# A change to a kernel

A Trainium2 kernel in raw Bass. Each change is traced through the code before it is run; then its result is given, and at the end why.

## The inputs

The reference program's inputs, by name, type and shape:

~~~text
L0_attn_x: float32 [1, 8192, 512]
L0_attn_W_in: float32 [512, 1536]
L0_attn_b_in: float32 [1536]
L0_attn_short_w: float32 [1536, 3]
L0_attn_short_b: float32 [1536]
L0_attn_W1: float32 [3, 64]
L0_attn_b1: float32 [64]
L0_attn_f1: float32 [64]
L0_attn_W2: float32 [64, 64]
L0_attn_b2: float32 [64]
L0_attn_f2: float32 [64]
L0_attn_W3: float32 [64, 512]
L0_attn_b3: float32 [512]
L0_attn_filter_bias: float32 [512]
L0_attn_W_out: float32 [512, 512]
L0_attn_b_out: float32 [512]
L0_ffn_controller: float32 [512, 32, 4]
L0_ffn_f1: float32 [512, 32, 4, 32]
L0_ffn_bias: float32 [32, 4, 32]
L0_ffn_f2: float32 [32, 4, 32, 512]
~~~

## The kernel

This version passes the check below. Parts that the changes do not touch are left out, as marked.

~~~python
from contextlib import ExitStack
import concourse.bass as bass
import numpy as np
from concourse import mybir
ALU = mybir.AluOpType
ACT = mybir.ActivationFunctionType
AX = mybir.AxisListType
F32 = mybir.dt.float32
F32R = mybir.dt.float32r
ds = bass.ds
P = 128
L = 8192
D = 512
DT = D // P
HID = 64
CH = 512
NCH = L // CH
NB = CH // P
N = 2 * L
N2 = 64
# ... lines 21 to 24 left out
ES = 128
# ... lines 26 to 30 left out
EPS = 1e-5
ONE = 1
class Semaphores:
    def __init__(self, ctx, nc):
        self.ctx, self.nc, self.new = ctx, nc, []
    def __call__(self, name):
        self.new.append(self.ctx.enter_context(self.nc.semaphore(name)))
        return self.new[-1]
    def start(self, nc):
        new, self.new = self.new, []
        with nc.Block() as block:
            def inc(part):
                def _(eng):
                    for made in new[part::5]:
                        eng.sem_clear(made)
                        eng.sem_inc(made, ONE)
                return _
            for part, on in enumerate((block.sync, block.scalar, block.vector, block.tensor, block.gpsimd)):
                on(inc(part))
class Steps:
    def __init__(self, eng, sem, base=0):
        self.eng, self.sem, self.base, self.n = eng, sem, base, 0
# ... lines 53 to 56 left out
def split_high(copy, high, x):
    return copy(high, x)
def split_low(eng, low, x, high):
    return eng.tensor_tensor(low, x, high.bitcast(F32), ALU.subtract)
# ... lines 61 to 64 left out
def pipelined(eng, count, body):
    def step(j, off):
        def at(lag):
            s, use = (off + lag) % 2, j + (off + lag) // 2
            return (s, use) if not isinstance(j, int) or 0 <= 2 * use + s < count else None
        body(at)
    for n in range(-4, 2):
        step(n // 2, n % 2)
    with eng.Fori(1, count // 2 - 2) as j:
        step(j, 0)
# ... lines 75 to 81 stand in the diff
    NS = 4
    with ExitStack() as ctx:
        def sb(name, shape, dt=F32):
            return ctx.enter_context(nc.sbuf_tensor("p_" + name, shape, dt))
# ... lines 86 to 101 stand in the diff
        w1, w2, par = sb("w1", [6, P]), sb("w2", [P, P]), sb("par", [P, 4])
        arg, turns, red = sb("arg", [P, HC]), sb("turns", [P, HC]), sb("red", [P, HC])
        h1, h2 = sb("h1", [P, HC]), sb("h2", [P, HC])
        ht = [sb(f"ht{s}", [P, 2, 2, HID]) for s in range(2)]
        hs = [sb(f"hs{s}", [P, 2 * J, 2, HID]) for s in range(2)]
        pu = [ps(f"pu{s}", [P, CH]) for s in range(3)]
        pv = ps("pv", [P, J, P])
# ... lines 109 to 115 stand in the diff
        v_ok, v_turned, vt_ok, s_ps, sout_ok = (sem(f"p_{n}") for n in ("v_ok", "v_turned", "vt_ok", "s_ps", "sout_ok"))
        arg_ps, arg2_ps, red_ok, red2_ok, h1_ok, h2_ok, f_chain, f_turned, ht_ok, h_ps, hs_ok = (
            sem(f"p_{n}") for n in ("arg_ps", "arg2_ps", "red_ok", "red2_ok", "h1_ok", "h2_ok", "f_chain", "f_turned",
                                    "ht_ok", "h_ps", "hs_ok"))
        pos_in, dft_in, x0_st, hs_st = ([sem(f"p_{n}{s}") for s in range(2)] for n in
# ... lines 121 to 123 left out
        STAGES = 2 * J
# ... lines 125 to 130 stand in the diff
            x0d = S["X0"].rearrange("(k p) t -> k p t", p=P)
            def load_x(g):
                if g:
                    sp.wait_ge(x_high, ONE + g)
                    sp.wait_ge(x_low, ONE + g)
                if g == 0:
                    sp.dma_start(xT[:, :, 0:HC], xs[:, :, 0:HC]).then_inc(x_in, 16)
                else:
                    sp.dma_start(xT[:], xs[:, :, HC + (g - 1) * CH:HC + g * CH]).then_inc(x_in, 16)
# ... lines 140 to 143 left out
            def load_dft(i):
# ... lines 145 to 152 stand in the diff
            sp.dma_start(damp[:], A["damp"]).then_inc(consts, 16)
            sp.dma_start(damp_c[:], A["damp_c"]).then_inc(consts, 16)
            sp.dma_start(ident[:], A["ident"]).then_inc(consts, 16)
            sp.wait_ge(zeroed, ONE + 2)
            for h in range(2):
                sp.dma_start(w1[3 * h:3 * h + 3, h * HID:(h + 1) * HID], A["W1"]).then_inc(f_in, 16)
                sp.dma_start(w2[h * HID:(h + 1) * HID, h * HID:(h + 1) * HID], A["W2"]).then_inc(f_in, 16)
                for j, n in enumerate(("b1", "f1", "b2", "f2")):
                    sp.dma_start(par[h * HID:(h + 1) * HID, j:j + 1],
                                 A[n].rearrange("(p a) -> p a", a=1)).then_inc(f_in, 16)
# ... lines 163 to 169 stand in the diff
                sp.dma_start(x0d[k, :, i * CH:(i + 1) * CH], t[0][m % 2][:]).then_inc(x0_st[m % 2], 16)
            def store_s(n):
                i, j, r = n // STAGES, n % STAGES // 2, n % 2
                sp.wait_ge(sout_ok, ONE + n + 1)
                sp.dma_start(S["SV"][:, r * N2 + i * J + j, :], sout[n % NS][:]).then_inc(s_st[n % NS], 16)
# ... lines 175 to 179 left out
            for i in range(NCH + 1):
                for x in range(W):
# ... lines 182 to 187 left out
                    if x == 0 and i + 2 <= NCH:
                        load_x(i + 2)
                    if x == 3 and 2 <= i + 1 < NCH:
# ... lines 191 to 197 stand in the diff
            for s in range(NS):
                sp.wait_ge(s_st[s], ONE + 16 * NCH * STAGES // NS)
        @block.gpsimd
        def _(pool):
            for g in range(NCH + 1):
                c = slice(0, HC if g == 0 else CH)
                pool.wait_ge(x_high, ONE + g + 1)
                if g >= 2:
                    pool.wait_ge(u_ps, ONE + (g - 1) * W)
                split_low(pool, xT_s[g % 2][1][:, :, c], xT[:, :, c], xT_s[g % 2][0][:, :, c]).then_inc(x_low, 1)
        @block.tensor
        def _(pe):
            def unit(g, x):
                u = g * W + x
                w = x % 3 * DT + x // 3
# ... lines 213 to 218 stand in the diff
                    else:
                        pe.wait_ge(t_ok, ONE + u - W - 2)
                    if u - 3 >= W:
                        m, r = (u - 3 - W) // 3, u % 3
# ... lines 223 to 256 left out
            def filter_turn(i):
                pe.wait_ge(h2_ok, ONE + i + 1)
                pe.wait_ge(ht_ok, ONE + i)
# ... lines 260 to 266 stand in the diff
            pe.wait_ge(f_in, ONE + 16 * NF)
            for i in range(NCH + 1):
                for x in range(W):
                    if i < NCH:
# ... lines 271 to 283 left out
        def _(act):
            def high(g):
# ... lines 286 to 296 left out
            def tap(i, x):
# ... lines 298 to 308 left out
                nc.scalar.activation(t[r][m % 2][:], pu[(W + n) % 3][:], ACT.Identity, bias=tbias[:, w:w + 1],
                                     scale=taps[:, w, 2:3]).then_inc(t_ok, 1)
                if i + 1 < NCH:
                    keep_halo(i + 1, x)
            def keep_vt(m):
# ... lines 314 to 317 left out
                nc.scalar.copy(vt[i % 2][:, :, k * P:(k + 1) * P], pv[:]).then_inc(vt_ok, 1)
            def keep_s(n):
# ... lines 320 to 322 left out
                nc.scalar.copy(sout[n % NS][:], pz[n % 2][:]).then_inc(sout_ok, 1)
            def sine(i, n):
                act.wait_ge((red_ok, red2_ok)[n], ONE + i + 1)
# ... lines 326 to 342 stand in the diff
                        if x == 2:
# ... lines 344 to 355 left out
                if i == NCH:
                    keep_s(NCH * STAGES - 1)
        @block.vector
# ... lines 359 to 367 stand in the diff
            step(dve.tensor_tensor(tsum[:], tsum[:], taps[:, :, 2], ALU.add))
            step(dve.tensor_tensor(tbias[:], bin_[:], tsum[:], ALU.mult))
# ... lines 370 to 376 stand in the diff
            magic = float(1.5 * 2 ** 23)
# ... lines 378 to 397 left out
            def taps_add(i, x):
# ... lines 399 to 401 left out
                T, U, B = t[r][m % 2], pu[(W + n) % 3], halo[i % 2]
# ... lines 403 to 425 left out
            def keep_hs(i):
                dve.wait_ge(h_ps, ONE + i + 1)
                if i >= 2:
                    dve.wait_ge(hs_st[i % 2], ONE + i // 2 * 32)
# ... lines 430 to 435 stand in the diff
                    break
                for x in range(W):
# ... lines 438 to 443 left out
                        angles(i, 1)
# ... lines 445 to 451 stand in the diff
    with ExitStack() as ctx:
        def sb(name, shape, dt=F32):
# ... lines 454 to 464 stand in the diff
        h_b = [sb(f"h_b{s}", [HID + 3, 2, 4 * B], F32R) for s in range(NH)]
# ... lines 466 to 469 left out
        z = [sb(f"z{s}", [P, 2, D]) for s in range(NZ)]
        pv = [ps(f"pv{s}", [P, D]) for s in range(2)]
# ... lines 472 to 480 stand in the diff
        ones_got = [sem(f"q_ones_got{s}") for s in range(NH)]
        turned = [sem(f"q_turned{s}") for s in range(NV)]
        stored = [sem(f"q_stored{s}") for s in range(NZ)]
        sem.start(nc)
        block = ctx.enter_context(nc.Block())
        @block.sync
        def _(sp):
            def load(p):
                s = p % NA
                if p >= NA:
                    sp.wait_ge(v_ps, ONE + 2 * (p - NA) + 2)
                    sp.wait_ge(h_ps, ONE + p - NA + 1)
                sp.dma_start(av[s][:], S["SV"][2 * p:2 * p + 2, 0:2 * N2, :].rearrange("a p c -> p a c")
                             ).then_inc(loaded[s], 16)
                sp.dma_start(ah[s][:], S["SH"][2 * p:2 * p + 2, :, :].rearrange("a p c -> p a c")
                             ).then_inc(loaded[s], 16)
# ... lines 497 to 502 left out
            def turn(p):
# ... lines 504 to 507 left out
                sp.dma_start(v_x[s][0:N2], v[s][N2:2 * N2]).then_inc(turned[s], 16)
                sp.dma_start(v_x[s][N2:2 * N2], v[s][0:N2]).then_inc(turned[s], 16)
            def store(p):
                s = p % NZ
                sp.wait_ge(z_ok, ONE + 2 * p + 2)
# ... lines 513 to 536 stand in the diff
                if 0 <= p + 2 < PAIRS:
                    turn(p + 2)
                if 0 <= p - 1:
# ... lines 540 to 550 stand in the diff
                if a == 0:
                    pe.wait_ge(loaded[s], ONE + (p // NA + 1) * 32)
# ... lines 553 to 579 left out
            def inverse(n):
# ... lines 581 to 583 left out
                pe.matmul(pz[n % 2][:], inv[:, 1 if n else 0, :], y[n % NY][:], start=True, stop=True
                          ).then_inc(z_ps, 1)
            for p in range(-2, PAIRS + 1):
                for a in range(2):
# ... lines 588 to 595 stand in the diff
                    if a == 0 and 0 <= p + 1 < PAIRS:
# ... lines 597 to 607 stand in the diff
                if p >= NV:
                    act.wait_ge(g_used, ONE + 4 * (p - NV) + 4)
                    act.wait_ge(turned[p % NV], ONE + (p // NV) * 32)
                nc.scalar.copy(v[p % NV][:, a, :], pv[a][:]).then_inc(v_ok, 1)
            def keep_h(p):
                act.wait_ge(h_ps, ONE + p + 1)
                if p >= NH:
                    act.wait_ge(g_ps, ONE + 4 * (p - NH) + 4)
                split_high(nc.scalar.copy, h_a[p % NH][:], ph[:]).then_inc(h_high, 1)
            def keep_z(n):
                p, a = n // 2, n % 2
                act.wait_ge(z_ps, ONE + n + 1)
                if p >= NZ:
# ... lines 621 to 626 stand in the diff
                    if 0 <= p - 1:
# ... lines 628 to 640 stand in the diff
                split_low(dve, h_b[s][0:HID], ph[0:HID], h_a[s][0:HID]).then_inc(h_ok, 1)
# ... lines 642 to 658 left out
            for n in range(SLOTS + 1):
                if n < SLOTS:
                    multiply(n)
                if n % 2 == 0 and n // 2 + 1 < PAIRS:
# ... lines 663 to 684 stand in the diff
        res = [sb(f"res{s}", [P, D]) for s in range(NR)]
        gate = [sb(f"gate{s}", [P, DT, P]) for s in range(2)]
        offs = [sb(f"offs{s}", [P, DT, P]) for s in range(2)]
# ... lines 688 to 718 stand in the diff
        def chosen(n):
            if n == TILES + 3:
                return range(UNITS, 2 * UNITS)
# ... lines 722 to 725 left out
        def _(sp):
# ... lines 727 to 729 left out
            td = S["TOOK"].rearrange("(u b p) h e -> u p b (h e)", b=4, p=P)
# ... lines 731 to 743 left out
            def load_x(n):
                s = n % NR
                if n >= NR:
                    sp.wait_ge(x1_st[s], ONE + n // NR * 16)
                    sp.wait_ge(x_turned, ONE + n - NR + 1)
                sp.dma_start(res[s][:], xd[n]).then_inc(x_in[s], 16)
            def store_x1(n):
                sp.wait_ge(out_ok, ONE + n + 1)
                sp.dma_start(x1d[n], res[n % NR][:]).then_inc(x1_st[n % NR], 16)
            def store_unit(u):
                sp.wait_ge(take_ok, ONE + UNITS + u + 1)
                sp.dma_start(S["TAKE"][:, u * 2 * UG * GT:(u + 1) * 2 * UG * GT],
# ... lines 756 to 776 stand in the diff
                    load_x(n + NZ)
                if 0 <= n + 1 and n + 1 + NZ < TILES:
                    load_z(n + 1 + NZ)
                    load_x0(n + 1 + NZ)
                if 0 <= n - 1 < TILES:
                    store_x1(n - 1)
            for u in range(UNITS):
                store_unit(u)
# ... lines 785 to 796 stand in the diff
                    pool.wait_ge(y1_ok, ONE + n - 1)
                pool.tensor_tensor(gate[n % 2][:], x0[n % NZ][:], grow_c[:, :, n:n + 1].to_broadcast([P, DT, P]),
                                   ALU.mult).then_inc(gate_ok, 1)
                pool.wait_ge(x_in[n % NR], ONE + (n // NR + 1) * 16)
# ... lines 801 to 807 stand in the diff
                if n >= 2:
# ... lines 809 to 822 left out
            def turn(n):
# ... lines 824 to 827 left out
                m.then_inc(x_turned, 1)
            def logits(n):
                pe.wait_ge(xT_ok, ONE + n + 1)
                pe.wait_ge(l_ok, ONE + n)
                for k in range(DT):
                    m = pe.matmul(pl[:], ctrl[:, k, :], xT[n % 2][:, k, :], start=(k == 0), stop=(k == DT - 1))
                m.then_inc(l_ps, 1)
# ... lines 835 to 846 stand in the diff
                if 0 <= n - 3 < TILES:
# ... lines 848 to 852 left out
            for v in range(2 * UNITS):
# ... lines 854 to 861 stand in the diff
                    act.wait_ge(y_ok, ONE + n - 1)
                for k in range(DT):
                    m = nc.scalar.activation(offs[n % 2][:, k, :], x0[n % NZ][:, k, :], ACT.Copy,
                                             scale=fbias[:, k:k + 1])
                m.then_inc(offs_ok, 1)
            def root(n):
                act.wait_ge(var_ok, ONE + n + 1)
                nc.scalar.activation(std[n % 2][:], mv[n % 2][:, 1:2], ACT.Sqrt, bias=eps[:]).then_inc(std_ok, 1)
            def finish(n):
                act.wait_ge(norm_ok, ONE + n + 1)
                nc.scalar.activation(res[n % NR][:], res[n % NR][:], ACT.Identity, bias=mv[n % 2][:, 3:4],
                                     scale=mv[n % 2][:, 2:3]).then_inc(out_ok, 1)
            def keep_x(n):
                act.wait_ge(x_turned, ONE + n + 1)
# ... lines 876 to 895 stand in the diff
                if 0 <= n - 3 < TILES:
# ... lines 897 to 905 left out
            for v in range(2 * UNITS):
# ... lines 907 to 913 stand in the diff
                if n >= 2:
                    dve.wait_ge(y_high, ONE + n - 1)
                    dve.wait_ge(y_low, ONE + n - 1)
                dve.tensor_tensor(y[s][:], pc[s][:], grow[:], ALU.mult).then_inc(c_used, 1)
                dve.wait_ge(c_used, ONE + n + 1)
                dve.wait_ge(gate_ok, ONE + n + 1)
                dve.tensor_tensor(y[s][:], y[s][:], gate[s][:], ALU.mult).then_inc(y1_ok, 1)
# ... lines 921 to 923 left out
            def scale(n):
# ... lines 925 to 929 left out
            def moments(n):
# ... lines 931 to 937 left out
                if n >= 2:
                    dve.wait_ge(out_ok, ONE + n - 1)
                dve.bn_aggr(mv[n % 2][:, 0:2], stats[n % 2][:]).then_inc(var_ok, 1)
            def low_y(n):
                dve.wait_ge(y_high, ONE + n + 1)
                if n >= 2:
                    dve.wait_ge(o_ps, ONE + n - 1)
                split_low(dve, y_s[n % 2][1][:], y[n % 2][:], y_s[n % 2][0][:]).then_inc(y_low, 1)
            def keep_logits(n):
# ... lines 947 to 952 stand in the diff
                dve.wait_ge(l_ok, ONE + (half + 1) * HALF)
                dve.tensor_reduce(top[u % 2][:], by_group, AX.X, ALU.max).then_inc(top_ok, 1)
                dve.wait_ge(top_ok, ONE + u + 1)
# ... lines 956 to 963 stand in the diff
                if 0 <= n - 1 < TILES:
                    scale(n - 1)
# ... lines 966 to 969 left out
                if 0 <= n - 3 < TILES:
# ... lines 971 to 976 stand in the diff
    EH = ES // 2
# ... lines 978 to 981 left out
    NO, NI, NR = 3, 2, 4
# ... lines 983 to 991 left out
    with ExitStack() as ctx:
        def sb(name, shape, dt=F32):
            return ctx.enter_context(nc.sbuf_tensor("e_" + name, shape, dt))
        taken = sb("taken", [P, DT * EH * GH])
        bias = sb("bias", [P, Q])
        eps = sb("eps", [P, 1])
# ... lines 998 to 1015 left out
        consts, eps_ok = sem("e_consts"), sem("e_eps_ok")
# ... lines 1017 to 1026 left out
        c_ps, res_ok, stats_ok, var_ok, std_ok, inv_ok, norm_ok, out_ok = (sem(f"e_{n}") for n in (
            "c_ps", "res_ok", "stats_ok", "var_ok", "std_ok", "inv_ok", "norm_ok", "out_ok"))
        sem.start(nc)
        block = ctx.enter_context(nc.Block())
# ... lines 1031 to 1051 left out
        def _(sp):
# ... lines 1053 to 1055 left out
            td = S["TOOK"].rearrange("(n a p) h e -> n h p a e", a=2, p=P)
# ... lines 1057 to 1095 left out
                sp.dma_start(tile, S["I"][4 * m:4 * m + 4].rearrange("g e d -> e g d")).then_inc(late_in[s], 16)
# ... lines 1097 to 1148 left out
        def _(pool):
            nc.gpsimd.memset(eps[:], EPS).then_inc(eps_ok, 1)
        @block.tensor
        def _(pe):
# ... lines 1153 to 1239 left out
        def _(act):
            dst = S["out"].rearrange("a (n p) d -> (a n) p d", p=P)
            act.wait_ge(eps_ok, ONE + 1)
            def root(m):
                act.wait_ge(var_ok, ONE + m + 1)
                nc.scalar.activation(std[m % 2][:], mv[m % 2][:, 1:2], ACT.Sqrt, bias=eps[:]).then_inc(std_ok, 1)
            def finish(m):
                act.wait_ge(norm_ok, ONE + m + 1)
                nc.scalar.activation(res_of(m), res_of(m), ACT.Identity, bias=mv[m % 2][:, 3:4],
                                     scale=mv[m % 2][:, 2:3]).then_inc(out_ok, 1)
                act.wait_ge(out_ok, ONE + m + 1)
                act.dma_start(dst[m], res_of(m)).then_inc(res_st[m % NR] if m < NT0 else late_st[(m - NT0) % NL], 16)
            def close(m):
                if m:
                    finish(m - 1)
                root(m)
            for c in range(STEPS):
                for j in range(PH):
                    keep_tile(act, nc.scalar.copy, c, 2 * j)
                    m = in_dispatch(c, j)
                    if m is not None:
                        close(m)
                for i in range(QH):
                    keep_out(act, nc.scalar.copy, 0, c * QH + i)
                    m = in_layers(c, i)
                    if m is not None:
                        close(m)
            for m in range(NT0, NT):
                close(m)
            finish(NT - 1)
        @block.vector
        def _(dve):
# ... lines 1272 to 1285 left out
            def scale(m):
# ... lines 1287 to 1316 left out
                        normed(m)
# ... lines 1318 to 1328 stand in the diff
    t = (np.arange(L, dtype=f) / f(L - 1)).astype(f)
    ang = (f(2.0 * np.pi) * np.arange(L, dtype=f) / f(L)).astype(f)
    phase = (f(0.0001) * ang).astype(f)
    pos = np.stack([t, np.cos(phase), -np.sin(phase)])[:, ::-1].reshape(3, N1, N2).transpose(0, 2, 1)
# ... lines 1333 to 1335 left out
    J = CH // N1
# ... lines 1337 to 1353 left out
    fwd = np.block([[C, -Sn], [Sn, C]])
    inv = np.block([[C, Sn], [-Sn, C]]) / N2
# ... lines 1356 to 1385 left out
def laid_out(inputs):
# ... lines 1387 to 1392 left out
    before = np.concatenate([np.zeros((1, 2, D), x.dtype), x[:-1, -2:]])
    a["L0_attn_xT"] = np.concatenate([before, x], axis=1).transpose(2, 1, 0).reshape(D, L + 2 * N1)
    a["L0_ffn_controller"] = a["L0_ffn_controller"].reshape(D, 4, Q).transpose(0, 2, 1).reshape(D, ES)
    f1 = a.pop("L0_ffn_f1").reshape(DT, P, 4, Q, EF).transpose(1, 3, 0, 2, 4).reshape(P, Q, 1, D)
    a["L0_ffn_bias"] = a["L0_ffn_bias"].reshape(4, Q, EF).transpose(0, 2, 1).reshape(P, Q)
# ... lines 1398 to 1404 stand in the diff
        A[name.replace("L0_attn_", "").replace("L0_", "")] = ap
    for name, shape in SCRATCH.items():
# ... lines 1407 to 1413 stand in the diff
    nc = bacc.Bacc("TRN2", target_bir_lowering=False, num_devices=1)
    arrays = laid_out(inputs)
    arrays.update(constants())
    build(nc, arrays)
    r = run_bass_kernel_spmd(nc, [{f"in_{name}": a for name, a in arrays.items()}], core_ids=[0])
    return r.results[0]["out_0"]
~~~

## The check

Each version is built for the chip and then run in the instruction-level simulator with its race detector on. The run must end, and the outputs must be finite and agree with the reference within bounds. A version can fail by a data race, a semaphore race, a deadlock, NaN or inf, wrong values, a read of memory that it has not written, or a refusal by the build. The simulator fills memory that was never written with NaN and refuses most reads of bytes that still belong to an earlier tile.

## Change 1, to the kernel above

~~~diff
--- before.py
+++ after.py
@@ -75,7 +75,19 @@
         step(j, 1)
     for n in range(count - 4, count + 1):
         step(n // 2, n % 2)
-def front_phase(nc, sem, A, S):
+def front_tables(ctx, nc):
+    def sb(name, shape, dt=F32):
+        return ctx.enter_context(nc.sbuf_tensor("f_" + name, shape, dt))
+    return {"fwd": sb("fwd", [P, 2, P]), "fwd_h": sb("fwd_h", [P, 2, 4 * N2]), "inv": sb("inv", [P, 2, P]),
+            "w_a": sb("w_a", [P, D], F32R), "w_b": sb("w_b", [HID + 3, D], F32R),
+            "ones": [sb(f"ones_{n}", [P, 4 * N2], F32R) for n in ("high", "low")]}
+def output_tables(ctx, nc):
+    def sb(name, shape, dt=F32):
+        return ctx.enter_context(nc.sbuf_tensor("t_" + name, shape, dt))
+    return {"wout": [sb(f"wout_{n}", [P, DT, D], F32R) for n in ("high", "low")], "ctrl": sb("ctrl", [P, DT, ES]),
+            "ident": sb("ident", [P, P]), "grow": sb("grow", [P, DT, P]), "grow_c": sb("grow_c", [P, DT, N2]),
+            "fbias": sb("fbias", [P, DT]), "bout": sb("bout", [P, D]), "side": sb("side", [P, 2]), "eps": sb("eps", [P, 1])}
+def front_phase(nc, sem, A, S, F):
     J = CH // N1
     W = 3 * DT
     HC = CH // 2
@@ -86,16 +98,19 @@
         def ps(name, shape):
             return ctx.enter_context(nc.psum_tensor("p_" + name, shape, F32))
         ident = sb("ident", [P, P])
-        win = sb("win", [P, DT, 3 * D])
         win_s = [sb(f"win_{n}", [P, DT, 3 * D], F32R) for n in ("high", "low")]
         taps, bin_, sbias = sb("taps", [P, W, 3]), sb("bin", [P, W]), sb("sbias", [P, W])
         tsum, tbias, nbin = sb("tsum", [P, W]), sb("tbias", [P, W]), sb("nbin", [P, W])
         damp, damp_c = sb("damp", [P, DT, CH]), sb("damp_c", [P, DT, NCH])
         xT = sb("xT", [P, DT, CH])
         xT_s = [[sb(f"xT_{n}{s}", [P, DT, CH], F32R) for n in ("high", "low")] for s in range(2)]
-        halo = [sb(f"halo{s}", [P, W, HC]) for s in range(2)]
+        shared = sb("shared", [P, W * HC + 2 * J * D])
+        halo = [sb("halo0", [P, W, HC])[:], shared[:, 0:W * HC].rearrange("p (w c) -> p w c", w=W)]
+        vt = [shared[:, W * HC + s * J * D:W * HC + (s + 1) * J * D].rearrange("p (j d) -> p j d", j=J) for s in range(2)]
+        win = [shared[:, x * DT * P:(x + 1) * DT * P].rearrange("p (k c) -> p k c", k=DT) for x in range(W)]
+        w_raw = [sb(f"w_raw{r}", [P, D]) for r in range(2)]
+        ones = sb("ones", [P, 4 * N2])
         t = [[sb(f"t{r}_{s}", [P, CH]) for s in range(2)] for r in range(3)]
-        vt = [sb(f"vt{s}", [P, J, D]) for s in range(2)]
         dft = [sb(f"dft{s}", [P, J, 2, P]) for s in range(2)]
         sout = [sb(f"sout{s}", [P, D]) for s in range(NS)]
         pos = [sb(f"pos{s}", [6, HC]) for s in range(2)]
@@ -109,7 +124,10 @@
         pz = [ps(f"ps{s}", [P, D]) for s in range(2)]
         pf = ps("pf", [P, 2, HC])
         p_h = ps("p_h", [P, 2 * J, HID])
-        w_in, consts, f_in, zeroed = sem("p_w_in"), sem("p_consts"), sem("p_f_in"), sem("p_zeroed")
+        carried, fw_in, ones_high, ones_st, fw_high = (sem(f"p_{n}") for n in (
+            "carried", "fw_in", "ones_high", "ones_st", "fw_high"))
+        ones_low, fw_low = sem("p_ones_low"), sem("p_fw_low")
+        w_in, consts, f_in, zeroed = [sem(f"p_w_in{x}") for x in range(W)], sem("p_consts"), sem("p_f_in"), sem("p_zeroed")
         w_high, w_low, bias_step, ready = (sem(f"p_{n}") for n in ("w_high", "w_low", "bias_step", "ready"))
         x_in, x_high, x_low = sem("p_x_in"), sem("p_x_high"), sem("p_x_low")
         u_ps, t_ok, halo_ok, chain = (sem(f"p_{n}") for n in ("u_ps", "t_ok", "halo_ok", "chain"))
@@ -125,6 +143,9 @@
         NW, NK, NF = 1, 6, 12
         sem.start(nc)
         block = ctx.enter_context(nc.Block())
+        def at(x):
+            w = x % 3 * DT + x // 3
+            return slice(w * P, (w + 1) * P)
         @block.sync
         def _(sp):
             xs = A["xT"].rearrange("(k p) t -> p k t", p=P)
@@ -145,8 +166,11 @@
                 if i >= 2:
                     sp.wait_ge(h_ps, ONE + i - 1)
                 sp.dma_start(dft[i % 2][:], A["dft1"][:, i * J:(i + 1) * J]).then_inc(dft_in[i % 2], 16)
-            sp.dma_start(win[:], A["W_in"].rearrange("(k p) w -> p k w", p=P)).then_inc(w_in, 16)
+            wd = A["W_in"].rearrange("(k p) w -> p k w", p=P)
             load_x(0)
+            for x in range(W):
+                sp.dma_start(win[x], wd[:, :, at(x)]).then_inc(w_in[x], 16)
+            load_x(1)
             sp.dma_start(taps[:], A["short_w"].rearrange("(w p) k -> p w k", p=P)).then_inc(consts, 16)
             sp.dma_start(bin_[:], A["b_in"]).then_inc(consts, 16)
             sp.dma_start(sbias[:], A["short_b"]).then_inc(consts, 16)
@@ -163,7 +187,15 @@
             for i in range(2):
                 load_pos(i)
                 load_dft(i)
-            load_x(1)
+            sp.dma_start(ones[:], A["ones"]).then_inc(fw_in, 16)
+            for r in range(2):
+                sp.dma_start(w_raw[0][r * HID:(r + 1) * HID, :], A["W3"]).then_inc(fw_in, 16)
+            sp.dma_start(w_raw[1][0:HID, :], A["W3"]).then_inc(fw_in, 16)
+            sp.dma_start(w_raw[1][HID:HID + 3, :], A["b3"].rearrange("(a c) -> a c", a=1).to_broadcast([3, D])
+                         ).then_inc(fw_in, 16)
+            sp.dma_start(F["fwd"][:], A["fwd"]).then_inc(carried, 16)
+            sp.dma_start(F["fwd_h"][:], A["fwd_h"]).then_inc(carried, 16)
+            sp.dma_start(F["inv"][:], A["inv"]).then_inc(carried, 16)
             def store_x0(m):
                 i, k = m // DT, m % DT
                 sp.wait_ge(chain, ONE + m * PER + 4)
@@ -191,7 +223,13 @@
                         load_pos(i + 1)
                     if x == 3 and 2 <= i < NCH:
                         load_dft(i)
+                if i == NCH - 1:
+                    sp.wait_ge(ones_low, ONE + 1)
+                    for n, part in enumerate((0, 0, 1)):
+                        sp.dma_start(S["ONES"][n], F["ones"][part][:].bitcast(F32)).then_inc(ones_st, 16)
             store_h(NCH - 1)
+            sp.wait_ge(carried, ONE + 48)
+            sp.wait_ge(ones_st, ONE + 48)
             for s in range(2):
                 sp.wait_ge(x0_st[s], ONE + 16 * NCH * DT // 2)
                 sp.wait_ge(hs_st[s], ONE + 32 * NCH // 2)
@@ -213,6 +251,8 @@
                 c = slice(0, HC if g == 0 else CH)
                 if x == 0:
                     pe.wait_ge(x_low, ONE + g + 1)
+                if g == 0:
+                    pe.wait_ge(w_low, ONE + x + 1)
                 if u >= 3:
                     if u - 3 < NCH * W:
                         pe.wait_ge(halo_ok, ONE + u - 2)
@@ -260,7 +300,6 @@
                 for b in range(2):
                     o = pe.transpose(pf[:, 1, b * P:(b + 1) * P], h2[:, b * P:(b + 1) * P], ident[:])
                 o.then_inc(f_turned, 1)
-            pe.wait_ge(w_low, ONE + DT)
             for x in range(W):
                 unit(0, x)
             pe.wait_ge(consts, ONE + 16 * NK)
@@ -326,17 +365,26 @@
                 if i:
                     act.wait_ge((arg2_ps, f_turned)[n], ONE + i)
                 nc.scalar.activation((h1, h2)[n][:], red[:], ACT.Sin).then_inc((h1_ok, h2_ok)[n], 1)
-            act.wait_ge(w_in, ONE + 16)
-            for c in range(DT):
-                split_high(nc.scalar.copy, win_s[0][:, c, :], win[:, c, :]).then_inc(w_high, 1)
+            def high_w(x):
+                act.wait_ge(w_in[x], ONE + 16)
+                split_high(nc.scalar.copy, win_s[0][:, :, at(x)], win[x]).then_inc(w_high, 1)
             high(0)
+            for x in range(4):
+                high_w(x)
             for x in range(W):
                 if x == 6:
                     high(1)
+                if x + 4 < W:
+                    high_w(x + 4)
                 act.wait_ge(u_ps, ONE + x + 1)
                 keep_halo(0, x)
             act.wait_ge(ready, ONE + 2)
             for i in range(NCH + 1):
+                if i == NCH - 2:
+                    act.wait_ge(fw_in, ONE + 80)
+                    split_high(nc.scalar.copy, F["ones"][0][:], ones[:]).then_inc(ones_high, 1)
+                    split_high(nc.scalar.copy, F["w_a"][:], w_raw[0][:]).then_inc(fw_high, 1)
+                    split_high(nc.scalar.copy, F["w_b"][:], w_raw[1][0:HID + 3, :]).then_inc(fw_high, 1)
                 for x in range(W):
                     if i < NCH:
                         tap(i, x)
@@ -359,9 +407,9 @@
         def _(dve):
             dve.memset(w1[:], 0.0).then_inc(zeroed, 1)
             dve.memset(w2[:], 0.0).then_inc(zeroed, 1)
-            for c in range(DT):
-                dve.wait_ge(w_high, ONE + c + 1)
-                split_low(dve, win_s[1][:, c, :], win[:, c, :], win_s[0][:, c, :]).then_inc(w_low, 1)
+            for x in range(W):
+                dve.wait_ge(w_high, ONE + x + 1)
+                split_low(dve, win_s[1][:, :, at(x)], win[x], win_s[0][:, :, at(x)]).then_inc(w_low, 1)
             dve.wait_ge(consts, ONE + 16 * NK)
             step = Steps(dve, bias_step)
             step(dve.tensor_tensor(tsum[:], taps[:, :, 0], taps[:, :, 1], ALU.add))
@@ -370,7 +418,7 @@
             dve.tensor_tensor(tbias[:], tbias[:], sbias[:], ALU.add).then_inc(ready, 1)
             step(dve.tensor_scalar(nbin[:], bin_[:], -1.0, None, ALU.mult))
             dve.wait_ge(halo_ok, ONE + W)
-            dve.tensor_copy(halo[0][:].rearrange("p w (a n) -> p w a n", a=2)[:, :, :, 0],
+            dve.tensor_copy(halo[0].rearrange("p w (a n) -> p w a n", a=2)[:, :, :, 0],
                             nbin[:].rearrange("p (w a) -> p w a", a=1).to_broadcast([P, W, 2])).then_inc(ready, 1)
             dve.wait_ge(ready, ONE + 2)
             dve.wait_ge(f_in, ONE + 16 * NF)
@@ -430,6 +478,13 @@
                 dve.tensor_copy(hs[i % 2][:], p_h[:].rearrange("p (j a) h -> p j a h", a=1).to_broadcast(
                     [P, 2 * J, 2, HID])).then_inc(hs_ok, 1)
             for i in range(NCH + 1):
+                if i == NCH - 1:
+                    w_a, w_b = F["w_a"], F["w_b"]
+                    dve.wait_ge(ones_high, ONE + 1)
+                    split_low(dve, F["ones"][1][:], ones[:], F["ones"][0][:]).then_inc(ones_low, 1)
+                    dve.wait_ge(fw_high, ONE + 2)
+                    split_low(dve, w_a[HID:P, :], w_raw[0][HID:P, :], w_a[HID:P, :]).then_inc(fw_low, 1)
+                    split_low(dve, w_b[HID:HID + 1, :], w_raw[1][HID:HID + 1, :], w_b[HID:HID + 1, :]).then_inc(fw_low, 1)
                 if i >= 2:
                     keep_hs(i - 2)
                 if i == NCH:
@@ -445,7 +500,7 @@
                     if x == 8:
                         keep_ht(i)
             keep_hs(NCH - 1)
-def frequency_phase(nc, sem, A, S):
+def frequency_phase(nc, sem, A, S, F, O):
     PAIRS = SLOTS // 2
     NA, NH, NV, NG, NY, NT2, NZ = 4, 3, 3, 3, 4, 2, 3
     B = N2
@@ -454,11 +509,8 @@
             return ctx.enter_context(nc.sbuf_tensor("q_" + name, shape, dt))
         def ps(name, shape):
             return ctx.enter_context(nc.psum_tensor("q_" + name, shape, F32))
-        fwd, fwd_h, inv = sb("fwd", [P, 2, P]), sb("fwd_h", [P, 2, 4 * B]), sb("inv", [P, 2, P])
-        w_raw = [sb(f"w_raw{j}", [P, D]) for j in range(2)]
-        w_a, w_b = sb("w_a", [P, D], F32R), sb("w_b", [HID + 3, D], F32R)
-        ones = sb("ones", [P, 4 * B])
-        ones_s = [sb(f"ones_{n}", [P, 4 * B], F32R) for n in ("high", "low")]
+        fwd, fwd_h, inv, w_a, w_b = F["fwd"], F["fwd_h"], F["inv"], F["w_a"], F["w_b"]
+        wout = sb("wout", [P, DT, D])
         av = [sb(f"av{s}", [P, 2, D]) for s in range(NA)]
         ah = [sb(f"ah{s}", [P, 2, 2 * HID]) for s in range(NA)]
         h_a = [sb(f"h_a{s}", [P, 2, 4 * B], F32R) for s in range(NH)]
@@ -472,9 +524,7 @@
         ph = ps("ph", [P, 2, 4 * B])
         pg = [ps(f"pg{r}", [P, D]) for r in range(NG)]
         pz = [ps(f"pz{s}", [P, D]) for s in range(2)]
-        consts, w_in, ones_in = sem("q_consts"), sem("q_w_in"), sem("q_ones_in")
-        w_high, w_ok, ones_high, ones_ok, ones_st = (sem(f"q_{n}") for n in (
-            "w_high", "w_ok", "ones_high", "ones_ok", "ones_st"))
+        carried, w_in, w_high, w_low = (sem(f"q_{n}") for n in ("carried", "w_in", "w_high", "w_low"))
         v_ps, v_ok, h_ps, h_high, h_ok, g_ps, g_used, y_ok, z_ps, z_ok = (sem(f"q_{n}") for n in (
             "v_ps", "v_ok", "h_ps", "h_high", "h_ok", "g_ps", "g_used", "y_ok", "z_ps", "z_ok"))
         loaded = [sem(f"q_loaded{s}") for s in range(NA)]
@@ -513,24 +563,11 @@
                 for r in range(2):
                     sp.dma_start(S["Z"][:, r * SLOTS + 2 * p:r * SLOTS + 2 * p + 2, :], z[s][r * N2:(r + 1) * N2]
                                  ).then_inc(stored[s], 16)
-            sp.dma_start(ones[:], A["ones"]).then_inc(ones_in, 16)
-            sp.dma_start(w_raw[0][0:HID, :], A["W3"]).then_inc(w_in, 16)
-            sp.dma_start(w_raw[0][HID:P, :], A["W3"]).then_inc(w_in, 16)
-            sp.dma_start(w_raw[1][0:HID, :], A["W3"]).then_inc(w_in, 16)
-            sp.dma_start(w_raw[1][HID:HID + 3, :], A["b3"].rearrange("(a c) -> a c", a=1).to_broadcast([3, D])
-                         ).then_inc(w_in, 16)
-            sp.dma_start(fwd[:], A["fwd"]).then_inc(consts, 16)
-            sp.dma_start(fwd_h[:], A["fwd_h"]).then_inc(consts, 16)
-            sp.dma_start(inv[:], A["inv"]).then_inc(consts, 16)
-            for p in range(NA):
+            for p in range(2):
                 load(p)
-            sp.wait_ge(ones_high, ONE + 1)
-            sp.wait_ge(ones_ok, ONE + 1)
-            for j, part in enumerate((0, 0, 1)):
-                sp.dma_start(S["ONES"][j], ones_s[part][:].bitcast(F32)).then_inc(ones_st, 16)
-            sp.wait_ge(ones_st, ONE + 48)
-            for p in range(NH - 1):
                 load_ones(p)
+            for p in range(2, NA):
+                load(p)
             for p in range(-2, PAIRS + 1):
                 if 0 <= p and p + NA < PAIRS:
                     load(p + NA)
@@ -540,11 +577,21 @@
                     store(p - 1)
                 if 0 <= p and p + NH - 1 < PAIRS:
                     load_ones(p + NH - 1)
+                if p == PAIRS // 4:
+                    sp.dma_start(wout[:], A["W_out"].rearrange("(k p) d -> p k d", p=P)).then_inc(w_in, 16)
+                    sp.dma_start(O["grow"][:], A["grow"]).then_inc(carried, 16)
+                    sp.dma_start(O["grow_c"][:], A["grow_c"]).then_inc(carried, 16)
+                    sp.dma_start(O["fbias"][:], A["filter_bias"]).then_inc(carried, 16)
+                    sp.dma_start(O["side"][:], A["side"]).then_inc(carried, 16)
+                    sp.dma_start(O["bout"][:], A["b_out"].rearrange("(a d) -> a d", a=1).to_broadcast([P, D])
+                                 ).then_inc(carried, 16)
+                    sp.dma_start(O["ctrl"][:], A["ffn_controller"].rearrange("(k p) e -> p k e", p=P)).then_inc(carried, 16)
+                    sp.dma_start(O["ident"][:], A["ident"]).then_inc(carried, 16)
+            sp.wait_ge(carried, ONE + 16 * 7)
             for s in range(NZ):
                 sp.wait_ge(stored[s], ONE + 32 * len(range(s, PAIRS, NZ)))
         @block.tensor
         def _(pe):
-            pe.wait_ge(consts, ONE + 16 * 3)
             def transform(n):
                 p, a = n // 2, n % 2
                 s = p % NA
@@ -588,8 +635,6 @@
                     if 0 <= p + 2 < PAIRS:
                         transform(2 * (p + 2) + a)
                     if 0 <= p < PAIRS:
-                        if p == 0 and a == 0:
-                            pe.wait_ge(w_ok, ONE + 2)
                         filters(2 * p + a)
                     if 0 <= p - 1:
                         inverse(2 * (p - 1) + a)
@@ -597,11 +642,6 @@
                         spectra(p + 1)
         @block.scalar
         def _(act):
-            act.wait_ge(ones_in, ONE + 16)
-            split_high(nc.scalar.copy, ones_s[0][:], ones[:]).then_inc(ones_high, 1)
-            act.wait_ge(w_in, ONE + 64)
-            split_high(nc.scalar.copy, w_a[:], w_raw[0][:]).then_inc(w_high, 1)
-            split_high(nc.scalar.copy, w_b[:], w_raw[1][0:HID + 3, :]).then_inc(w_high, 1)
             def keep_v(n):
                 p, a = n // 2, n % 2
                 act.wait_ge(v_ps, ONE + n + 1)
@@ -621,6 +661,9 @@
                     act.wait_ge(stored[p % NZ], ONE + (p // NZ) * 32)
                 nc.scalar.copy(z[p % NZ][:, a, :], pz[a][:]).then_inc(z_ok, 1)
             for p in range(-2, PAIRS + 1):
+                if p == PAIRS // 2:
+                    act.wait_ge(w_in, ONE + 16)
+                    split_high(nc.scalar.copy, O["wout"][0][:], wout[:]).then_inc(w_high, 1)
                 for a in range(2):
                     if 0 <= p + 2 < PAIRS:
                         keep_v(2 * (p + 2) + a)
@@ -628,13 +671,13 @@
                         keep_z(2 * (p - 1) + a)
                     if a == 0 and 0 <= p + 1 < PAIRS:
                         keep_h(p + 1)
+        @block.gpsimd
+        def _(pool):
+            nc.gpsimd.memset(O["eps"][:], EPS)
+            pool.wait_ge(w_high, ONE + 1)
+            split_low(pool, O["wout"][1][:], wout[:], O["wout"][0][:]).then_inc(w_low, 1)
         @block.vector
         def _(dve):
-            dve.wait_ge(ones_high, ONE + 1)
-            split_low(dve, ones_s[1][:], ones[:], ones_s[0][:]).then_inc(ones_ok, 1)
-            dve.wait_ge(w_high, ONE + 2)
-            split_low(dve, w_a[HID:P, :], w_raw[0][HID:P, :], w_a[HID:P, :]).then_inc(w_ok, 1)
-            split_low(dve, w_b[HID:HID + 1, :], w_raw[1][HID:HID + 1, :], w_b[HID:HID + 1, :]).then_inc(w_ok, 1)
             def low_h(p):
                 s = p % NH
                 dve.wait_ge(h_high, ONE + p + 1)
@@ -663,22 +706,19 @@
                     low_h(n // 2 + 1)
                 if n:
                     add(n - 1)
-def output_phase(nc, sem, A, S):
+def output_phase(nc, sem, A, S, O):
     TILES = N2
     HALF = TILES // 2
     UG = 16
     UNITS = N1 // UG
-    NZ, NR = 3, 6
+    NZ, NR, NK = 3, 6, 4
     with ExitStack() as ctx:
         def sb(name, shape):
             return ctx.enter_context(nc.sbuf_tensor("o_" + name, shape, F32))
         def ps(name, shape):
             return ctx.enter_context(nc.psum_tensor("o_" + name, shape, F32))
-        wout = sb("wout", [P, DT, D])
-        ctrl = sb("ctrl", [P, DT, ES])
-        ident = sb("ident", [P, P])
-        grow, grow_c = sb("grow", [P, DT, P]), sb("grow_c", [P, DT, N2])
-        fbias, bout, eps = sb("fbias", [P, DT]), sb("bout", [P, D]), sb("eps", [P, 1])
+        ctrl, ident, grow, grow_c, fbias, bout, eps, side, wout_s = (O[n] for n in (
+            "ctrl", "ident", "grow", "grow_c", "fbias", "bout", "eps", "side", "wout"))
         zin = [sb(f"zin{s}", [P, 2, D]) for s in range(NZ)]
         idft = [sb(f"idft{s}", [P, 2, P]) for s in range(NZ)]
         x0 = [sb(f"x0{s}", [P, DT, P]) for s in range(NZ)]
@@ -688,31 +728,28 @@
         y = [sb(f"y{s}", [P, DT, P]) for s in range(2)]
         y_s = [[ctx.enter_context(nc.sbuf_tensor(f"o_y_{n}{s}", [P, DT, P], F32R)) for n in ("high", "low")]
                for s in range(2)]
-        wout_s = [ctx.enter_context(nc.sbuf_tensor(f"o_wout_{n}", [P, DT, D], F32R)) for n in ("high", "low")]
         stats = [sb(f"stats{s}", [P, 6]) for s in range(2)]
         mv = [sb(f"mv{s}", [P, 4]) for s in range(2)]
         std = [sb(f"std{s}", [P, 1]) for s in range(2)]
         xT = [sb(f"xT{s}", [P, DT, P]) for s in range(2)]
         logit = sb("logit", [P, N1, 2, GT])
         top = [sb(f"top{s}", [P, UG]) for s in range(2)]
-        took = [sb(f"took{s}", [P, 4, 2, 2, ES // 2]) for s in range(2)]
-        side = sb("side", [P, 2])
+        took = [sb(f"took{s}", [P, 4, 2, 2, ES // 2]) for s in range(NK)]
         pc = [ps(f"pc{s}", [P, DT, P]) for s in range(2)]
         po = [ps(f"po{s}", [P, D]) for s in range(2)]
         px = ps("px", [P, DT, P])
         pl = ps("pl", [P, P])
         pt = [ps(f"pt{s}", [P, 4, ES]) for s in range(2)]
-        consts, eps_ok = sem("o_consts"), sem("o_eps_ok")
         z_in, x0_in = ([sem(f"o_{n}{s}") for s in range(NZ)] for n in ("z_in", "x0_in"))
         x_in, x1_st = ([sem(f"o_{n}{s}") for s in range(NR)] for n in ("x_in", "x1_st"))
-        take_st, took_st = sem("o_take_st"), [sem(f"o_took_st{s}") for s in range(2)]
+        take_st, took_st = sem("o_take_st"), [sem(f"o_took_st{s}") for s in range(NK)]
         (c_ps, c_used, gate_ok, offs_ok, y1_ok, y_ok, x_sum, o_ps, res_ok, stats_ok, var_ok, std_ok, inv_ok, norm_ok,
-         out_ok, x_turned, xT_ok, l_ps, l_ok, top_ok, take_ok, t_ps, took_ok) = (sem(f"o_{n}") for n in (
+         out_ok, x_turned, xT_ok, l_ps, l_ok, top_ok, take_ok, t_ps) = (sem(f"o_{n}") for n in (
              "c_ps", "c_used", "gate_ok", "offs_ok", "y1_ok", "y_ok", "x_sum", "o_ps", "res_ok", "stats_ok", "var_ok",
              "std_ok", "inv_ok", "norm_ok", "out_ok", "x_turned", "xT_ok", "l_ps", "l_ok", "top_ok", "take_ok",
-             "t_ps", "took_ok"))
-        w_high, w_low, y_high, y_low = (sem(f"o_{n}") for n in ("w_high", "w_low", "y_high", "y_low"))
-        NCONST = 8
+             "t_ps"))
+        took_ok = [sem(f"o_took_ok{s}") for s in range(2)]
+        y_high, y_low = sem("o_y_high"), sem("o_y_low")
         tie = np.linspace(0.0, 1e-06, GT, dtype=np.float32)
         sem.start(nc)
         block = ctx.enter_context(nc.Block())
@@ -756,21 +793,12 @@
                              logit[:, u * UG:(u + 1) * UG].rearrange("p g r t -> p (g r t)")).then_inc(take_st, 16)
                 for b in range(2):
                     v = 2 * u + b
-                    sp.wait_ge(took_ok, ONE + v + 1)
-                    sp.dma_start(td[v], took[v % 2][:].rearrange("p b h g e -> p b (h g e)")).then_inc(took_st[v % 2], 16)
+                    for s in range(2):
+                        sp.wait_ge(took_ok[s], ONE + v + 1)
+                    sp.dma_start(td[v], took[v % NK][:].rearrange("p b h g e -> p b (h g e)")).then_inc(took_st[v % NK], 16)
             for n in range(NZ):
                 load_z(n)
                 load_x0(n)
-                if n == 0:
-                    sp.dma_start(grow[:], A["grow"]).then_inc(consts, 16)
-                    sp.dma_start(grow_c[:], A["grow_c"]).then_inc(consts, 16)
-                    sp.dma_start(fbias[:], A["filter_bias"]).then_inc(consts, 16)
-                    sp.dma_start(side[:], A["side"]).then_inc(consts, 16)
-                    sp.dma_start(bout[:], A["b_out"].rearrange("(a d) -> a d", a=1).to_broadcast([P, D])
-                                 ).then_inc(consts, 16)
-                    sp.dma_start(wout[:], A["W_out"].rearrange("(k p) d -> p k d", p=P)).then_inc(consts, 16)
-                    sp.dma_start(ctrl[:], A["ffn_controller"].rearrange("(k p) e -> p k e", p=P)).then_inc(consts, 16)
-                    sp.dma_start(ident[:], A["ident"]).then_inc(consts, 16)
                 load_x(n)
             for n in STEPS:
                 if 0 <= n and n + NZ < TILES:
@@ -785,12 +813,10 @@
             for s in range(NR):
                 sp.wait_ge(x1_st[s], ONE + 16 * len(range(s, TILES, NR)))
             sp.wait_ge(take_st, ONE + 16 * UNITS)
-            for s in range(2):
-                sp.wait_ge(took_st[s], ONE + 16 * UNITS)
+            for s in range(NK):
+                sp.wait_ge(took_st[s], ONE + 16 * 2 * UNITS // NK)
         @block.gpsimd
         def _(pool):
-            nc.gpsimd.memset(eps[:], EPS).then_inc(eps_ok, 1)
-            pool.wait_ge(consts, ONE + 16 * NCONST)
             for n in range(TILES):
                 pool.wait_ge(x0_in[n % NZ], ONE + (n // NZ + 1) * 16)
                 if n >= 2:
@@ -801,7 +827,6 @@
                 pool.tensor_tensor(res[n % NR][:], res[n % NR][:], bout[:], ALU.add).then_inc(x_sum, 1)
         @block.tensor
         def _(pe):
-            pe.wait_ge(consts, ONE + 16 * NCONST)
             def conv(n):
                 s = n % NZ
                 pe.wait_ge(z_in[s], ONE + (n // NZ + 1) * 32)
@@ -835,12 +860,12 @@
             def turn_take(v):
                 pe.wait_ge(take_ok, ONE + UNITS + v // 2 + 1)
                 if v >= 2:
-                    pe.wait_ge(took_ok, ONE + v - 1)
+                    for s in range(2):
+                        pe.wait_ge(took_ok[s], ONE + v - 1)
                 for b in range(4):
                     g = v * UG // 2 + 2 * b
                     m = pe.transpose(pt[v % 2][:, b, :], logit[:, g:g + 2].rearrange("p g r t -> p (g r t)"), ident[:])
                 m.then_inc(t_ps, 1)
-            pe.wait_ge(w_low, ONE + 1)
             for n in STEPS:
                 if 0 <= n + 1 < TILES:
                     conv(n + 1)
@@ -854,8 +879,6 @@
                 turn_take(v)
         @block.scalar
         def _(act):
-            act.wait_ge(eps_ok, ONE + 1)
-            act.wait_ge(consts, ONE + 16 * NCONST)
             def offset(n):
                 act.wait_ge(x0_in[n % NZ], ONE + (n // NZ + 1) * 16)
                 if n >= 2:
@@ -876,20 +899,17 @@
                 if n >= 2:
                     act.wait_ge(l_ps, ONE + n - 1)
                 nc.scalar.copy(xT[n % 2][:], px[:]).then_inc(xT_ok, 1)
-            def keep_took(u):
-                act.wait_ge(t_ps, ONE + u + 1)
-                if u >= 2:
-                    act.wait_ge(took_st[u % 2], ONE + u // 2 * 16)
-                for g in range(2):
-                    m = nc.scalar.activation(took[u % 2][:, :, :, g, :], pt[u % 2][:].rearrange("p b (h e) -> p b h e", h=2),
-                                             ACT.Copy, scale=side[:, g:g + 1])
-                m.then_inc(took_ok, 1)
+            def keep_took(v):
+                act.wait_ge(t_ps, ONE + v + 1)
+                if v >= NK:
+                    act.wait_ge(took_st[v % NK], ONE + v // NK * 16)
+                nc.scalar.activation(took[v % NK][:, :, :, 0, :], pt[v % 2][:].rearrange("p b (h e) -> p b h e", h=2),
+                                     ACT.Copy, scale=side[:, 0:1]).then_inc(took_ok[0], 1)
             def high_y(n):
                 act.wait_ge(y_ok, ONE + n + 1)
                 if n >= 2:
                     act.wait_ge(o_ps, ONE + n - 1)
                 split_high(nc.scalar.copy, y_s[n % 2][0][:], y[n % 2][:]).then_inc(y_high, 1)
-            split_high(nc.scalar.copy, wout_s[0][:], wout[:]).then_inc(w_high, 1)
             for n in range(2):
                 offset(n)
             for n in STEPS:
@@ -907,7 +927,6 @@
                 keep_took(v)
         @block.vector
         def _(dve):
-            dve.wait_ge(consts, ONE + 16 * NCONST)
             def gated(n):
                 s = n % 2
                 dve.wait_ge(c_ps, ONE + n + 1)
@@ -947,6 +966,12 @@
                 dve.wait_ge(l_ps, ONE + n + 1)
                 dve.tensor_scalar(logit[:, :, n // HALF, n % HALF], pl[:], float(tie[n % HALF]), None, ALU.add
                                   ).then_inc(l_ok, 1)
+            def keep_took(v):
+                dve.wait_ge(took_ok[0], ONE + v + 1)
+                if v >= NK:
+                    dve.wait_ge(took_st[v % NK], ONE + v // NK * 16)
+                dve.tensor_scalar(took[v % NK][:, :, :, 1, :], pt[v % 2][:].rearrange("p b (h e) -> p b h e", h=2),
+                                  side[:, 1:2], None, ALU.mult).then_inc(took_ok[1], 1)
             def choose(u):
                 half, g = u // UNITS, u % UNITS * UG
                 by_group = logit[:, g:g + UG, half, :]
@@ -956,8 +981,6 @@
                 dve.tensor_tensor(by_group, by_group,
                                   top[u % 2][:].rearrange("p (g a) -> p g a", a=1).to_broadcast([P, UG, GT]),
                                   ALU.is_equal).then_inc(take_ok, 1)
-            dve.wait_ge(w_high, ONE + 1)
-            split_low(dve, wout_s[1][:], wout[:], wout_s[0][:]).then_inc(w_low, 1)
             for n in STEPS:
                 if 0 <= n + 1 < TILES:
                     gated(n + 1)
@@ -971,6 +994,11 @@
                     keep_logits(n - 3)
                 for u in chosen(n):
                     choose(u)
+                    if u > UNITS:
+                        for b in range(2):
+                            keep_took(2 * (u - UNITS - 1) + b)
+            for b in range(2):
+                keep_took(2 * UNITS - 2 + b)
 def experts_phase(nc, sem, A, S):
     GH = P
     NH = G // GH
@@ -1318,11 +1346,17 @@
             for m in range(NT0, NT):
                 normed(m)
             scale(NT - 1)
-PHASES = [front_phase, frequency_phase, output_phase, experts_phase]
-def program(nc, A, S, phases=None):
-    for phase in phases or PHASES:
+def program(nc, A, S):
+    def run(phase, *tables):
         with ExitStack() as ctx:
-            phase(nc, Semaphores(ctx, nc), A, S)
+            phase(nc, Semaphores(ctx, nc), A, S, *tables)
+    with ExitStack() as made:
+        F = front_tables(made, nc)
+        run(front_phase, F)
+        O = output_tables(made, nc)
+        run(frequency_phase, F, O)
+        run(output_phase, O)
+    run(experts_phase)
 def constants():
     f = np.float32
     c = {"ident": np.eye(P), "side": np.eye(2)[np.arange(P) // GT % 2]}
@@ -1398,7 +1432,7 @@
     f2 = a.pop("L0_ffn_f2").reshape(4, Q, EF, D).transpose(0, 2, 1, 3).reshape(P, Q, 1, D)
     a["L0_ffn_f"] = np.concatenate([f1, f2], axis=2)
     return {name: np.ascontiguousarray(v) for name, v in a.items()}
-def build(nc, arrays, debug=(), phases=None):
+def build(nc, arrays, debug=()):
     A, S = {}, {}
     for name, a in arrays.items():
         ap = nc.dram_tensor(f"in_{name}", a.shape, F32, kind="ExternalInput").ap()
@@ -1407,7 +1441,7 @@
         kind = "ExternalOutput" if name in debug else "Internal"
         S[name] = nc.dram_tensor("s_" + name, shape, F32, kind=kind).ap()
     S["out"] = nc.dram_tensor("out_0", (1, L, D), F32, kind="ExternalOutput").ap()
-    program(nc, A, S, phases)
+    program(nc, A, S)
 def kernel(**inputs):
     import concourse.bacc as bacc
     from concourse.bass_utils import run_bass_kernel_spmd
~~~

### Trace

1. Hunks in order.
- `front_tables` / `output_tables`: SBUF tables F and O that outlive a phase.
- Front buffers: `win`, `halo[1]` and `vt` become views of `shared`; `w_raw` and `ones` are added.
- Front semaphores: `w_in` becomes 12; `carried`, `fw_in`, `ones_high/low/st` and `fw_high/low` are new. `at(x)` is new.
- Front SP: twelve weight loads, `load_x(1)` earlier, table loads, the ONES store, two end waits.
- Front PE, ACT, DVE: per-slice weight split, table splits near the end.
- Frequency: preamble removed; `wout` and the O tables loaded at `PAIRS//4`, ACT split at `PAIRS//2`, a gpsimd block added.
- Output: constants and their waits removed; `took` gets 4 slots and `took_ok` becomes a pair (ACT half, DVE half).
- `program` and `build`: nesting and arguments.

2. Sizes of the views. `pos` is reshaped to (3, N1, N2) from L = 8192 with N2 = 64, so N1 = 128 and J = 4. `shared` holds 12*256 + 2*4*512 = 7168 floats. `halo[1]` is 0..3071, `vt[0]` is 3072..5119, `vt[1]` is 5120..7167. `win[11]` ends at 6144, in bounds. `win[0..5]` lie under `halo[1]`, `win[6..9]` under `vt[0]`, `win[10..11]` under `vt[1]`.

3. Can ACT overwrite a `win` slice that DVE still reads? `halo[1]` is first written by `keep_halo(1, x)` inside `tap(0, x)`. Before that, ACT waited `u_ps` >= ONE+12. PE's `unit(0, x)` waits `w_low` >= ONE+x+1, which DVE raises on completing the read of `win[x]`. ACT's own reads raised `w_high`, which DVE awaited first. All reads of `win` therefore precede any `halo[1]` or `vt` write, and the DMA writes precede those reads through `w_in[x]`. Closed by `pe.wait_ge(w_low, ONE + x + 1)` followed by `act.wait_ge(u_ps, ONE + x + 1)`.

4. Does the new prologue lock? SP: `load_x(0)`, 12 weight loads, then `load_x(1)` waits `x_high` and `x_low` >= ONE+1. ACT `high(0)` needs only load 0, and Pool follows with its low half. ACT then does slices 0..3; DVE answers with `w_low` 1..4. At x=0 ACT does `high_w(4)` and waits `u_ps` 1, which needs `w_low` 1. At x=6 `high(1)` needs load 1, which depends on nothing later. At x=7 it does `high_w(11)`, and from x=8 none. PE unit 11 needs `halo_ok` 9, given after ACT x=8. No cycle. `x_in` is not met early: load 1 is issued only after `x_high`, which `high(0)` raises.

5. Columns. `at(x)` uses w = x%3*DT + x//3, the expression in `unit`. x=5 gives w = 9, columns 1152..1279, in the load, both splits and the unit. The 12 values cover 0..11. PE units for g >= 1 come after `w_low` 12 on the same queue.

6. Front tables. `fw_in` gets ones, two W3 halves, W3 again and b3: five loads, 80, matching `ONE + 80`. The three copies follow at i=14 on ACT. DVE at i=15 waits `ones_high` 1 and `fw_high` 2. Its inputs `w_raw[0][HID:P]` and `w_a[HID:P]` both start at partition 64, the same quadrant, so the Trainium skill's VectorE hang rule (two SBUF inputs in different quadrants) is not met. `w_raw[1]` rows 0..66 are loaded and exactly those are read.

7. ONES store. SP at i=15 waits `ones_low` 1. DVE raises it at the start of its i=15 pass after ACT's `ones_high`, so both halves are written. SP had already waited on stores during those rounds; DVE's table work waits only on ACT at i=14. No cycle. `ones_st` reaches 48 and `carried` 48, both awaited before the phase ends, so the later `load_ones` reads landed DRAM data.

8. Who orders F before the frequency phase's PE? DMA tables: the end wait on `carried`. `w_a` and `w_b`: `fw_low` is never awaited. The DVE writes are followed by the rest of i=15 and `keep_hs(NCH - 1)`, whose `hs_ok` feeds the last store; SP waits `hs_st` before the end. Engine queues of VectorE are strict FIFO according to the Trainium skill's PSUM page. Two block boundaries, including `sem.start`, then stand between. The boundary is not printed, but memory and semaphores are already handed from phase to phase across it.

9. Front space in bytes: F 10240, ident 512, win_s 49152, small vectors 384, damp 8192, damp_c 256, xT 8192, xT_s 32768, shared 28672, halo0 12288, w_raw 4096, ones 1024, t 12288, dft 8192, sout 8192, pos 2048, w1/w2/par 1040, arg/turns/red 3072, h1/h2 2048, ht 2048, hs 8192. Total 202896 against about 212992: it fits, and the old layout for the changed buffers was larger (65536 against 56320).

10. Frequency. Initial loads are 0, 1 with ones 0, 1, then loads 2, 3: the same set as before. At p = PAIRS//4 SP issues seven `carried` loads, matching `16 * 7`, and one `w_in`. ACT waits `w_in` at the later p = PAIRS//2, and SP needs only `z_ok` of earlier pairs to reach its point. Pool reads `wout` after `w_high`, which follows `w_in`. Pool operands are all SBUF, which is legal. The removed waits on `consts`, `w_ok` and `ones_in` covered bytes now finished in the front phase.

11. `O["eps"]` is memset by Pool with no increment and read by ACT's `root` in the output phase; `O["wout"][1]` is written by Pool with an unawaited `w_low`. Is either read early? Both readers stand behind the end of the frequency block and the `sem.start` block. If that boundary did not join engine completion this would be a race; no printed line shows such a gap, and the split is issued around mid-phase. It remains the softest point.

12. Output `took`. UNITS = 8, so v = 0..15, with four stores per slot: the final wait is 16*16/4 = 64. For v=4, ACT and DVE wait `took_st[0]` >= ONE+16, the store of v=0, which SP issues after both `took_ok` >= ONE+1. For v=15, slot 3 waits 48, the stores of 3, 7 and 11.

13. Do ACT and DVE meet in a PSUM bank? `pt[s]` is 4*128*4 = 2048 bytes, one bank each; the total is 2+2+1+1+2 = 8 banks. DVE waits `took_ok[0]` >= ONE+v+1, so ACT has finished that bank and may only be in the other. PE's turn v waits both `took_ok` >= ONE+v-1, meaning v-2 is done by both. Closed.

14. DVE interleaving. At n = TILES+3, u=8 has no keep; u=9 keeps 0, 1; u=15 keeps 12, 13; then 14, 15. `keep_took(0)` needs PE turn 0, which needs `take_ok` of unit 8, already given. `keep_took(4)` at u=11 needs stored v=0, which needs only `took_ok` pair 1. No deadlock. The DVE operand is a PSUM fp32 input, output `[P,4,2,64]`, with pointer scalar `side[:, 1:2]`: legal, and the value equals ACT's Copy with scale.

15. Output space: F 10240, O 24092, logit 32768, took 16384 and the rest come to about 142 KB, which fits. Allocation nests last-in first-out.

16. Weighing. The riskiest new accesses are the `halo[1]`/`vt` writes over `win`, closed by the `w_low` to `u_ps` chain. What remains is the reliance on phase boundaries, as for `eps`, `w_a`, `w_b` and both halves of `wout`. No fault is found in counts, slots or banks; the forecast is a pass.

Verdict before the run: it passes the check (chance of passing: 87 in 100).

### Result

The version passed the check. It also gave the right result on a Trainium2 chip.

## Why change 1 passed

A near version failed with a semaphore race:

~~~text
SemaphoreRace: Activation (I-4673) waits for semaphore $107 p_w_in >= 17, which can be met by SP (I-180) (incremented it to 17) and also by SP (I-189) (incremented it to 161): on hardware the wait may pass after either.
~~~

From that version to this one:

~~~diff
--- before.py
+++ after.py
@@ -128,5 +128,5 @@
             "carried", "fw_in", "ones_high", "ones_st", "fw_high"))
         ones_low, fw_low = sem("p_ones_low"), sem("p_fw_low")
-        w_in, consts, f_in, zeroed = sem("p_w_in"), sem("p_consts"), sem("p_f_in"), sem("p_zeroed")
+        w_in, consts, f_in, zeroed = [sem(f"p_w_in{x}") for x in range(W)], sem("p_consts"), sem("p_f_in"), sem("p_zeroed")
         w_high, w_low, bias_step, ready = (sem(f"p_{n}") for n in ("w_high", "w_low", "bias_step", "ready"))
         x_in, x_high, x_low = sem("p_x_in"), sem("p_x_high"), sem("p_x_low")
@@ -170,5 +170,5 @@
             load_x(0)
             for x in range(W):
-                sp.dma_start(win[x], wd[:, :, at(x)]).then_inc(w_in, 16)
+                sp.dma_start(win[x], wd[:, :, at(x)]).then_inc(w_in[x], 16)
             load_x(1)
             sp.dma_start(taps[:], A["short_w"].rearrange("(w p) k -> p w k", p=P)).then_inc(consts, 16)
@@ -367,5 +367,5 @@
                 nc.scalar.activation((h1, h2)[n][:], red[:], ACT.Sin).then_inc((h1_ok, h2_ok)[n], 1)
             def high_w(x):
-                act.wait_ge(w_in, ONE + (x + 1) * 16)
+                act.wait_ge(w_in[x], ONE + 16)
                 split_high(nc.scalar.copy, win_s[0][:, :, at(x)], win[x]).then_inc(w_high, 1)
             high(0)
~~~

The easiest place to break is the input weight load, which used to be one DMA and is now twelve. SP issues `sp.dma_start(win[x], wd[:, :, at(x)]).then_inc(w_in[x], 16)` for all twelve slices, with no wait between them. Each slice has its own semaphore, so `act.wait_ge(w_in[x], ONE + 16)` can be met only by the load of slice x.

The near version put all twelve on one `w_in` and waited `ONE + (x + 1) * 16`. Its message names the first wait, `>= 17`, which can be met by I-180 (to 17) and also by I-189 (to 161 = 1 + 10 * 16). By that count these are likely the first and the tenth load.

The rule is in the message, and the Trainium skill's DMA page gives the mechanism. A DMA's count of 16 comes from up to 16 engines that finish independently, so later loads' early completions can fill the count while slice 0 is still landing. `high_w(0)` could then split unlanded bytes.

The kernel before the change had one load on `w_in` and one wait for 16, so nothing could be confused.

Reusing the `win` bytes is a separate risk. It is closed by `pe.wait_ge(w_low, ONE + x + 1)` and by ACT's `u_ps` waits up to `ONE + 12` before the first `tap`.

The trace in hindsight. The forecast was right. Step 3 comes nearest: it closes the reuse of `win` and names `w_in[x]`, but no step asks why twelve semaphores are needed, which is the risk the near version shows.

Step 10 is false in "SP needs only `z_ok` of earlier pairs": `load` also waits `v_ps` and `h_ps`.

Step 14 is false in "which needs only `took_ok` pair 1": `store_unit` first waits `take_ok` at `ONE + UNITS + u + 1`, ONE + 9 for u = 0, already met there.

The sums 202896 and 24092 recount. Steps 8 and 11 rested on unprinted phase boundaries. The checker accepted them; one correct chip run does not prove that ordering.

To carry over. When one load is split into several DMAs in flight together and a consumer waits for each piece, check that each piece has its own semaphore. A rising threshold on a shared one does not identify which piece has landed.
